# A change to a kernel

A Trainium2 kernel in Tile for eight cores. Each change is traced through the code before it is run; then its result is given, and at the end why.

## The inputs

From the reference program:

~~~python
kernel_name = 'mk_prb_d1_jaxref_r4_f24f47'
~~~

The reference program's inputs, by name, type and shape, before any split over the cores:

~~~text
L0_attn_x: bfloat16 [16, 1024, 256]
L0_attn_w_qkv: bfloat16 [768, 256]
L0_attn_b_qkv: bfloat16 [768]
L0_attn_w_out: bfloat16 [256, 256]
L0_attn_b_out: bfloat16 [256]
L0_ffn_base_w: bfloat16 [256, 256]
L0_ffn_base_b: bfloat16 [256]
L0_ffn_lora_A: bfloat16 [256, 8]
L0_ffn_lora_B: bfloat16 [8, 8, 256]
L0_ffn_router_w: bfloat16 [8, 256]
L0_ffn_router_b: bfloat16 [8]
~~~

## The kernel

This version passes the check below.

~~~python
from collections import deque
import ml_dtypes
import numpy as np
import concourse.bass as bass
from concourse import mybir
F32 = mybir.dt.float32
BF = mybir.dt.bfloat16
AF = mybir.ActivationFunctionType
ALU = mybir.AluOpType
AX = mybir.AxisListType
PSUM = bass.MemoryType.PSUM
T, D, H, DH = 1024, 256, 16, 16
NBLK = T // 128
SWAP32 = [i ^ 1 for i in range(32)]
def input_shard_spec():
    return {"L0_attn_x": (("core_a", "core_b", "hbm"), None, None)}
def _rope_tables():
    inv = (1.0 / 10000.0 ** (np.arange(0, DH, 2, dtype=np.float32) / np.float32(DH))).astype(np.float32)
    ang = np.arange(T, dtype=np.float32)[None, :] * inv[:, None]
    cos, sin = np.cos(ang), np.sin(ang)
    ct = np.zeros((128, T), np.float32)
    st = np.zeros((128, T), np.float32)
    for p in range(128):
        i = (p % DH) // 2
        ct[p] = cos[i]
        st[p] = -sin[i] if p % 2 == 0 else sin[i]
    return ct.astype(ml_dtypes.bfloat16), st.astype(ml_dtypes.bfloat16)
def head_of(g, i):
    t, v = g // 2, g % 2
    return 8 * t + 2 * i + v
class K:
    pass
def kernel(tc, ins, outs):
    nc = tc.nc
    out = outs[0]
    x = ins["L0_attn_x"]
    ct_np, st_np = _rope_tables()
    ct_d = nc.inline_tensor(ct_np, name="rope_cos")
    st_d = nc.inline_tensor(st_np, name="rope_sin")
    id_d = nc.inline_tensor(np.eye(128, dtype=np.float32).astype(ml_dtypes.bfloat16), name="ident")
    msk = np.zeros((128, 2), np.float32)
    for p in range(128):
        msk[p, (p // DH) % 2] = 1.0
    mk_d = nc.inline_tensor(msk, name="headmask")
    ET = mybir.EngineType
    with (
        tc.tile_pool(name="const", bufs=1) as cp,
        tc.tile_pool(name="work", bufs=2) as wp,
        tc.tile_pool(name="prp", bufs=3) as prp,
        tc.tile_pool(name="pp", bufs=7) as ppool,
        tc.tile_pool(name="psS", bufs=3, space=PSUM) as psS,
        tc.tile_pool(name="psA", bufs=1, space=PSUM) as psA,
        tc.tile_pool(name="psM", bufs=1, space=PSUM) as psM,
        nc.allow_low_precision(reason="bf16 activations"),
        tc.manual_schedule(engines={ET.PE, ET.Activation, ET.DVE, ET.Pool, ET.SP}),
    ):
        xs = cp.tile([128, 16, D], BF, name="xs")
        xv = x.rearrange("b (k p) f -> p (b k) f", p=128)
        wq_raw = cp.tile([128, 6, D], BF, name="wq_raw")
        wqv = ins["L0_attn_w_qkv"].rearrange("(t p) d -> p t d", p=128)
        ident = cp.tile([128, 128], BF, name="ident")
        ct = cp.tile([128, T], BF, name="ct")
        st = cp.tile([128, T], BF, name="st")
        hm = cp.tile([128, 2], F32, name="hm")
        bqk_b = cp.tile([128, 4], BF, name="bqk_b")
        bv = cp.tile([128, D], BF, name="bv")
        br = cp.tile([128, 8], BF, name="br")
        wo_raw = cp.tile([128, 2, D], BF, name="wo_raw")
        bw_raw = cp.tile([128, 2, D], BF, name="bw_raw")
        AR = cp.tile([128, 2, 16], BF, name="AR")
        rw_raw = cp.tile([8, D], BF, name="rw_raw")
        Bm_raw = cp.tile([64, D], BF, name="Bm_raw")
        bo2 = cp.tile([1, 2, D], BF, name="bo2")
        nc.gpsimd.memset(ident[:], 1.0)
        nc.gpsimd.affine_select(
            ident[:], ident[:], pattern=[[1, 128]], compare_op=ALU.is_equal, fill=0.0, base=0, channel_multiplier=-1
        )
        nc.sync.dma_start(out=xs[:, 0:2, :], in_=xv[:, 0:2, :])
        nc.scalar.dma_start(out=wq_raw[:, 0:4, :], in_=wqv[:, 0:4, :])
        nc.sync.dma_start(out=ct[:], in_=ct_d[:, :])
        with nc.allow_non_contiguous_dma(reason="tiny bias"):
            nc.scalar.dma_start(
                out=bqk_b[:], in_=ins["L0_attn_b_qkv"][0:512].rearrange("(t p) -> p t", p=128)
            )
        nc.sync.dma_start(out=st[:], in_=st_d[:, :])
        nc.scalar.dma_start(out=hm[:], in_=mk_d[:, :])
        nc.sync.dma_start(out=xs[:, 2:4, :], in_=xv[:, 2:4, :])
        nc.sync.dma_start(out=wq_raw[:, 4:6, :], in_=wqv[:, 4:6, :])
        nc.sync.dma_start(out=bv[:], in_=ins["L0_attn_b_qkv"][512:768].partition_broadcast(128))
        for c in range(1, 4):
            nc.sync.dma_start(out=xs[:, 4 * c : 4 * c + 4, :], in_=xv[:, 4 * c : 4 * c + 4, :])
        nc.sync.dma_start(out=wo_raw[:], in_=ins["L0_attn_w_out"].rearrange("(t p) d -> p t d", p=128))
        nc.sync.dma_start(out=bw_raw[:], in_=ins["L0_ffn_base_w"].rearrange("(t p) d -> p t d", p=128))
        nc.sync.dma_start(out=rw_raw[:], in_=ins["L0_ffn_router_w"][:, :])
        nc.sync.dma_start(out=AR[:, :, 0:8], in_=ins["L0_ffn_lora_A"].rearrange("(k p) r -> p k r", p=128))
        nc.sync.dma_start(out=Bm_raw[:], in_=ins["L0_ffn_lora_B"].rearrange("e r d -> (e r) d"))
        nc.sync.dma_start(out=br[:], in_=ins["L0_ffn_router_b"][:].partition_broadcast(128))
        nc.sync.dma_start(out=bo2[:, 0, :], in_=ins["L0_attn_b_out"][:].unsqueeze(0))
        nc.sync.dma_start(out=bo2[:, 1, :], in_=ins["L0_ffn_base_b"][:].unsqueeze(0))
        eps = 1e-5
        half = cp.tile([128, 4], F32, name="half")
        nc.gpsimd.memset(half[:], -0.5)
        B = []
        for b in range(2):
            k = K()
            k.xnT = cp.tile([128, 2, T], BF, name=f"xnT{b}")
            k.mv = cp.tile([128, 8, 2], F32, name=f"mv{b}")
            k.rstd = cp.tile([128, 8], F32, name=f"rstd{b}")
            k.KT = [cp.tile([128, T], BF, name=f"KT{b}{t}") for t in range(2)]
            k.Q = [[cp.tile([128, T], BF, name=f"Q{b}{t}{v}") for v in range(2)] for t in range(2)]
            k.V = cp.tile([128, 8, H, 32], BF, name=f"V{b}")
            k.zT = cp.tile([65, T], BF, name=f"zT{b}")
            k.pre = [None] * 2
            B.append(k)
        On = [cp.tile([128, 16, 32], BF, name=f"On{i}") for i in range(2)]
        mine = cp.tile([128, 16, D], BF, name="mine")
        every = cp.tile([128, 8, 16, D], BF, name="every")
        WT = cp.tile([128, 2, 768], BF, name="WT")
        WTs = cp.tile([128, 2, 512], BF, name="WTs")
        bqk = cp.tile([128, 4], F32, name="bqk")
        bqks = cp.tile([128, 4], F32, name="bqks")
        baseT = cp.tile([128, 2, D], BF, name="baseT")
        Wo = cp.tile([128, 4, D], BF, name="Wo")
        Bm = cp.tile([65, D], BF, name="Bm")
        wpad = cp.tile([128, 2, 4, 4, 32], BF, name="wpad")
        def ln_stats(b, js):
            k = B[b]
            for j in js:
                stt = wp.tile([128, 6], F32, name="bn")
                nc.vector.bn_stats(stt[:], xs[:, 8 * b + j, :])
                nc.vector.bn_aggr(k.mv[:, j, :], stt[:])
        def ln_rstd(b, j0, n):
            k = B[b]
            vs = wp.tile([128, 4], F32, name="vs")
            nc.gpsimd.tensor_scalar(vs[:, 0:n], k.mv[:, j0 : j0 + n, 1], eps, None, ALU.add)
            nc.gpsimd.tensor_tensor(k.rstd[:, j0 : j0 + n], vs[:, 0:n], half[:, 0:n], ALU.pow)
        def ln_apply(b, j, o):
            k = B[b]
            nc.vector.tensor_scalar(
                o, xs[:, 8 * b + j, :], k.mv[:, j, 0:1], k.rstd[:, j : j + 1], ALU.subtract, ALU.mult
            )
        def ln_seg(b, j0, n):
            k = B[b]
            xn = wp.tile([128, 4, D], BF, name="xn")
            ln_stats(b, range(j0, j0 + n // 2))
            yield 200 * n
            ln_stats(b, range(j0 + n // 2, j0 + n))
            ln_rstd(b, j0, n)
            yield 200 * n
            for j in range(n):
                ln_apply(b, j0 + j, xn[:, j, :])
            yield 260 * n
            for j1 in range(0, n, 2):
                ps = psM.tile([128, 2, 512], BF, name="M")
                for j in range(2):
                    for kt in range(2):
                        nc.tensor.transpose(
                            ps[:, kt, 128 * j : 128 * j + 128],
                            xn[:, j1 + j, 128 * kt : 128 * kt + 128],
                            ident[:],
                        )
                a = 128 * (j0 + j1)
                nc.vector.tensor_copy(k.xnT[:, :, a : a + 256], ps[:, :, 0:256])
                yield 600
        def qk_mm(b, j0, n, t, isk, swapped, p):
            k = B[b]
            col = 128 * t + (256 if isk else 0)
            w = WTs if swapped else WT
            for kt in range(2):
                nc.tensor.matmul(
                    p,
                    lhsT=w[:, kt, col : col + 128],
                    rhs=k.xnT[:, kt, 128 * j0 : 128 * (j0 + n)],
                    start=kt == 0,
                    stop=kt == 1,
                )
        def qk_seg(b, j0, n, t, isk):
            k = B[b]
            bi = (2 if isk else 0) + t
            sl = slice(128 * j0, 128 * (j0 + n))
            w = 128 * n
            p1 = psM.tile([128, 512], F32, name="M")
            qk_mm(b, j0, n, t, isk, False, p1[:, 0:w])
            t1 = wp.tile([128, 512], BF, name="t1")
            nc.vector.scalar_tensor_tensor(
                t1[:, 0:w], p1[:, 0:w], bqk[:, bi : bi + 1], ct[:, sl], ALU.add, ALU.mult
            )
            yield 200 * n
            p2 = psM.tile([128, 512], F32, name="M")
            qk_mm(b, j0, n, t, isk, True, p2[:, 0:w])
            t2 = wp.tile([128, 512], BF, name="t2")
            nc.vector.scalar_tensor_tensor(
                t2[:, 0:w], p2[:, 0:w], bqks[:, bi : bi + 1], st[:, sl], ALU.add, ALU.mult
            )
            if isk:
                nc.vector.tensor_tensor(k.KT[t][:, sl], t1[:, 0:w], t2[:, 0:w], ALU.add)
            else:
                nc.vector.tensor_tensor(t1[:, 0:w], t1[:, 0:w], t2[:, 0:w], ALU.add)
                for v in range(2):
                    nc.gpsimd.tensor_scalar(k.Q[t][v][:, sl], t1[:, 0:w], hm[:, v : v + 1], None, ALU.mult)
            yield 260 * n
        def v_pair(b, j0):
            k = B[b]
            ps = psM.tile([128, 2, D], F32, name="M")
            for jj in range(2):
                j = j0 + jj
                for kt in range(2):
                    nc.tensor.matmul(
                        ps[:, jj, :],
                        lhsT=k.xnT[:, kt, 128 * j : 128 * j + 128],
                        rhs=WT[:, kt, 512:768],
                        start=kt == 0,
                        stop=kt == 1,
                    )
            nc.vector.tensor_tensor(
                k.V[:, j0 : j0 + 2, :, 0:16],
                ps[:].rearrange("p j (h d) -> p j h d", h=H),
                bv[:].rearrange("p (h d) -> p h d", h=H).unsqueeze(1).broadcast_to([128, 2, H, DH]),
                ALU.add,
            )
            yield 750
        def prep_rest():
            nc.gpsimd.memset(wpad[:], 0.0)
            for g in range(4):
                t, v = g // 2, g % 2
                src = wo_raw[:].rearrange("p n (t i v d) -> p n t i v d", t=2, i=4, v=2)[:, :, t, :, v, :]
                nc.gpsimd.tensor_copy(wpad[:, :, g, :, 0:16], src)
            bps = psM.tile([128, 2, 512], BF, name="M")
            for kt in range(2):
                for n in range(2):
                    nc.tensor.transpose(
                        bps[:, kt, 128 * n : 128 * n + 128], bw_raw[:, n, 128 * kt : 128 * kt + 128], ident[:]
                    )
                nc.tensor.transpose(
                    bps[:, kt, 256:264], rw_raw[:, 128 * kt : 128 * kt + 128], ident[0:8, 0:8]
                )
            nc.vector.tensor_copy(baseT[:], bps[:, :, 0:256])
            nc.vector.tensor_copy(AR[:, :, 8:16], bps[:, :, 256:264])
            yield 800
            ops = psM.tile([128, 4, D], BF, name="M")
            for g in range(4):
                for n in range(2):
                    nc.tensor.transpose(
                        ops[:, g, 128 * n : 128 * n + 128],
                        wpad[:, n, g, :, :].rearrange("p i d -> p (i d)"),
                        ident[:],
                    )
            nc.vector.tensor_copy(Wo[:], ops[:])
            yield 1100
            nc.vector.tensor_scalar(Bm[0:64, :], Bm_raw[:], 2.0, None, ALU.mult)
            nc.vector.tensor_tensor(Bm[64:65, :], bo2[:, 0, :], bo2[:, 1, :], ALU.add)
            yield 400
        def ffn(b):
            k = B[b]
            ps = psM.tile([128, 8, 16], F32, name="M")
            for j in range(8):
                for kt in range(2):
                    nc.tensor.matmul(
                        ps[:, j, :],
                        lhsT=k.xnT[:, kt, 128 * j : 128 * j + 128],
                        rhs=AR[:, kt, :],
                        start=kt == 0,
                        stop=kt == 1,
                    )
            lg = wp.tile([128, 8, 8], F32, name="lg")
            mid = wp.tile([128, 8, 8], F32, name="mid")
            nc.vector.tensor_tensor(
                lg[:], ps[:, :, 8:16], br[:].unsqueeze(1).broadcast_to([128, 8, 8]), ALU.add
            )
            nc.vector.tensor_copy(mid[:], ps[:, :, 0:8])
            mx = wp.tile([128, 8], F32, name="mx")
            nc.vector.tensor_reduce(mx[:], lg[:], AX.X, ALU.max)
            nc.vector.tensor_tensor(lg[:], lg[:], mx[:].unsqueeze(2).broadcast_to([128, 8, 8]), ALU.subtract)
            yield 800
            ge = wp.tile([128, 8, 8], F32, name="ge")
            nc.scalar.activation(ge[:], lg[:], AF.Exp)
            yield 0
            yield 1700
            sm = wp.tile([128, 8], F32, name="sm")
            nc.vector.tensor_reduce(sm[:], ge[:], AX.X, ALU.add)
            nc.vector.reciprocal(sm[:], sm[:])
            gb = wp.tile([128, 8, 8], BF, name="gb")
            nc.vector.tensor_tensor(gb[:], ge[:], sm[:].unsqueeze(2).broadcast_to([128, 8, 8]), ALU.mult)
            z = wp.tile([128, 8, 64], BF, name="z")
            nc.vector.tensor_tensor(
                z[:].rearrange("p j (e r) -> p j e r", e=8),
                gb[:].unsqueeze(3).broadcast_to([128, 8, 8, 8]),
                mid[:].unsqueeze(2).broadcast_to([128, 8, 8, 8]),
                ALU.mult,
            )
            yield 1200
            zp = psM.tile([64, 1024], BF, name="M")
            for j in range(8):
                nc.tensor.transpose(zp[:, 128 * j : 128 * j + 128], z[:, j, :], ident[:])
            nc.vector.tensor_copy(k.zT[0:64, :], zp[:])
            yield 1100
            for j in range(8):
                ps = psM.tile([128, D], F32, name="M")
                tk = slice(128 * j, 128 * j + 128)
                for kt in range(2):
                    nc.tensor.matmul(
                        ps[:], lhsT=k.xnT[:, kt, tk], rhs=baseT[:, kt, :], start=kt == 0, stop=False
                    )
                nc.tensor.matmul(ps[:], lhsT=k.zT[:, tk], rhs=Bm[:], start=False, stop=True)
                if j % 4 == 0:
                    k.pre[j // 4] = prp.tile([128, 4, D], F32, name="pre")
                nc.vector.tensor_tensor(k.pre[j // 4][:, j % 4, :], ps[:], xs[:, 8 * b + j, :], ALU.add)
                yield 600
        def oproj(b, OT, j):
            k = B[b]
            ps = psM.tile([128, D], F32, name="M")
            off = 128 * (j % 4)
            for g in range(4):
                nc.tensor.matmul(
                    ps[:],
                    lhsT=OT[g][:, off : off + 128],
                    rhs=Wo[:, g, :],
                    start=g == 0,
                    stop=g == 3,
                )
            nc.vector.tensor_tensor(mine[:, 8 * b + j, :], ps[:], k.pre[j // 4][:, j % 4, :], ALU.add)
            yield 700
        ov = out.rearrange("(r b) (k p) f -> p r (b k) f", b=2, p=128)
        def send(cc, si, lo, n):
            inc = cc.remote_dma_broadcast_einops(
                every[:, :, lo : lo + n, :],
                mine[:, lo : lo + n, :],
                remote_sem=cc.sems[si],
                repeat="R p b f -> S p R b f",
            )
            cc.wait_inc(cc.sems[si], inc, acquire=[every[:, :, lo : lo + n, :]])
        def store(lo, n, engs):
            for r in range(8):
                engs[r % len(engs)].dma_start(out=ov[:, r, lo : lo + n, :], in_=every[:, r, lo : lo + n, :])
        misc = deque()
        done = set()
        budget = [0.0]
        def add(key, cost, gen):
            misc.append([key, cost, gen])
        def step():
            try:
                return next(misc[0][2])
            except StopIteration:
                done.add(misc.popleft()[0])
                return 0
        def pump(amount):
            budget[0] = min(budget[0] + amount, 1500.0)
            while misc and budget[0] > 0:
                budget[0] -= step()
        def need(keys):
            while misc and any(m[0] in keys for m in misc):
                step()
        def drain(gen):
            for _ in gen:
                pass
        def load():
            return sum(m[1] for m in misc)
        SEGS = [[(0, 2), (2, 2), (4, 4)], [(0, 4), (4, 4)]]
        def add_seg(b, j0, n, what):
            for it in what:
                if it == "ln":
                    add(("ln", b, j0), 660 * n + 300 * n, ln_seg(b, j0, n))
                elif it[0] == "v":
                    for jj in range(0, n, 2):
                        add(("v", b, j0), 750, v_pair(b, j0 + jj))
                else:
                    t = int(it[1])
                    add((it[0], b, j0, t), 460 * n, qk_seg(b, j0, n, t, it[0] == "k"))
        def keys_s(b, q0, w, t):
            r = []
            for j0, n in SEGS[b]:
                if 128 * j0 < q0 + w:
                    r.append(("k", b, j0, t))
                    if 128 * (j0 + n) > q0:
                        r.append(("q", b, j0, t))
            return r
        def keys_v(b, jmax):
            return [("v", b, j0) for j0, n in SEGS[b] if j0 <= jmax]
        def units(q0, w):
            pcs = []
            for j in range((q0 + w) // 128):
                qs = max(q0, 128 * j)
                pcs.append((j, qs - q0, q0 + w - qs))
            res = []
            rest = pcs[:]
            while rest:
                first = rest.pop(0)
                cur, tot = [first], first[2]
                for p in rest[:]:
                    if tot + p[2] <= 512:
                        cur.append(p)
                        tot += p[2]
                        rest.remove(p)
                co, lst = 0, []
                for (j, qo, ww) in cur:
                    lst.append((j, qo, co, ww))
                    co += ww
                res.append(lst)
            return res
        pend = deque()
        def flush_pv(n):
            while len(pend) > n:
                pend.popleft()()
        def normalize(acc, q0, w, OT, g):
            nb = w // 32
            t1 = wp.tile([128, 16, 32], F32, name="nt")
            nc.vector.transpose(t1[:, 0:nb, :].rearrange("p a b -> p (a b)"), acc[:, 0:w])
            rc = wp.tile([128, 16], F32, name="rc")
            nc.vector.reciprocal(rc[:, 0:nb], t1[:, 0:nb, 16])
            o = On[g % 2]
            nc.vector.tensor_tensor(
                o[:, 0:nb, 0:16],
                t1[:, 0:nb, 0:16],
                rc[:, 0:nb].unsqueeze(2).broadcast_to([128, nb, 16]),
                ALU.mult,
            )
            if g not in OT:
                OT[g] = wp.tile([128, 512], BF, name=f"OT{g}")
            lo = q0 % 512
            nc.vector.transpose(OT[g][:, lo : lo + w], o[:, 0:nb, :].rearrange("p a b -> p (a b)"))
        def group(b, q0, w, g, rate, OT):
            k = B[b]
            t, v = g // 2, g % 2
            need(keys_s(b, q0, w, t))
            spec = units(q0, w)
            accbox = []
            nun = len(spec)
            for ui, pieces in enumerate(spec):
                W = sum(p[3] for p in pieces)
                Ps = []
                for pr in range(2):
                    heads = (2 * pr, 2 * pr + 1)
                    s = psS.tile([128, 2, 512], F32, name="S")
                    for (j, qo, co, ww) in pieces:
                        for hi, i in enumerate(heads):
                            nc.tensor.matmul(
                                s[:, hi, co : co + ww],
                                lhsT=k.KT[t][32 * i : 32 * i + 32, 128 * j : 128 * j + 128],
                                rhs=k.Q[t][v][32 * i : 32 * i + 32, q0 + qo : q0 + qo + ww],
                                start=True,
                                stop=True,
                                tile_position=(32 * i, 0),
                            )
                    P = ppool.tile([128, 2, 512], BF, name="P")
                    nc.scalar.activation(P[:, :, 0:W], s[:, :, 0:W], AF.Exp, scale=0.25)
                    for (j, qo, co, ww) in pieces:
                        if 128 * j >= q0:
                            nc.gpsimd.affine_select(
                                P[:, :, co : co + 128],
                                P[:, :, co : co + 128],
                                pattern=[[0, 2], [1, 128]],
                                compare_op=ALU.is_ge,
                                fill=0.0,
                                base=0,
                                channel_multiplier=-1,
                            )
                    Ps.append(P)
                def pv(ui=ui, pieces=pieces, Ps=Ps):
                    if ui == 0:
                        accbox.append(psA.tile([128, 512], F32, name="A"))
                    acc = accbox[0]
                    for pi, (j, qo, co, ww) in enumerate(pieces):
                        for i in range(4):
                            h = head_of(g, i)
                            nc.tensor.matmul(
                                acc[32 * i : 32 * i + 32, qo : qo + ww],
                                lhsT=k.V[:, j, h, :],
                                rhs=Ps[i // 2][:, i % 2, co : co + ww],
                                start=ui == 0 and pi == 0,
                                stop=ui == nun - 1 and pi == len(pieces) - 1,
                                tile_position=(0, 32 * i),
                                skip_group_check=True,
                            )
                    if ui == nun - 1:
                        normalize(acc, q0, w, OT, g)
                pv.norm = ui == nun - 1
                pv.v = keys_v(b, max(p[0] for p in pieces))
                pend.append(pv)
                r = rate * W / 512.0
                if len(pend) > 2:
                    need(pend[0].v)
                    if not pend[0].norm:
                        pump(r / 2)
                        r = r / 2
                flush_pv(2)
                pump(r)
        k0 = B[0]
        ln_stats(0, range(2))
        ln_rstd(0, 0, 2)
        xn = wp.tile([128, 4, D], BF, name="xn")
        for j in range(2):
            ln_apply(0, j, xn[:, j, :])
        wps = psS.tile([128, 2, 1024], BF, name="S")
        def wt_transpose(ts):
            for t in ts:
                for kt in range(2):
                    nc.tensor.transpose(
                        wps[:, kt, 128 * t : 128 * t + 128], wq_raw[:, t, 128 * kt : 128 * kt + 128], ident[:]
                    )
        def wt_evac(t):
            def two(ap):
                return ap[:, :, 0:512].rearrange("p k (s c) -> p k s c", s=2)[:, :, :, 128 * t : 128 * t + 128]
            nc.scalar.copy(two(WT), two(wps))
            sv = two(wps).rearrange("p k s (a two) -> p k s a two", two=2)
            dv = two(WTs).rearrange("p k s (a two) -> p k s a two", two=2)
            for kt in range(2):
                nc.scalar.copy(dv[:, kt, :, :, 0], sv[:, kt, :, :, 1])
                nc.scalar.copy(dv[:, kt, :, :, 1], sv[:, kt, :, :, 0])
        wt_transpose((0, 2, 1, 3))
        wt_evac(0)
        nc.gpsimd.tensor_copy(bqk[:], bqk_b[:])
        nc.vector.stream_shuffle(bqks[:], bqk[:], SWAP32)
        nc.gpsimd.memset(k0.V[:, 0:2, :, 16:32], 1.0)
        xp = [psM.tile([128, 512], BF, name="M"), psA.tile([128, 512], BF, name="A")]
        for j in range(2):
            for kt in range(2):
                nc.tensor.transpose(
                    xp[kt][:, 128 * j : 128 * j + 128], xn[:, j, 128 * kt : 128 * kt + 128], ident[:]
                )
        nc.vector.tensor_copy(k0.xnT[:, 0, 0:256], xp[0][:, 0:256])
        nc.scalar.copy(k0.xnT[:, 1, 0:256], xp[1][:, 0:256])
        s1 = psS.tile([128, 2, 512], F32, name="S")
        s2 = psS.tile([128, 2, 512], F32, name="S")
        a1 = psA.tile([128, 512], F32, name="A")
        a2 = psM.tile([128, 512], F32, name="M")
        pq = (s1[:, 0, 0:256], s2[:, 0, 0:256])
        pk = (a1[:, 0:256], a2[:, 0:256])
        for isk, (p1, p2) in ((False, pq), (True, pk)):
            qk_mm(0, 0, 2, 0, isk, False, p1)
            qk_mm(0, 0, 2, 0, isk, True, p2)
        for isk, (p1, p2) in ((False, pq), (True, pk)):
            bi = 2 if isk else 0
            t1 = wp.tile([128, 512], BF, name="t1")
            t2 = wp.tile([128, 512], BF, name="t2")
            nc.vector.scalar_tensor_tensor(
                t1[:, 0:256], p1, bqk[:, bi : bi + 1], ct[:, 0:256], ALU.add, ALU.mult
            )
            nc.scalar.activation(t2[:, 0:256], p2, AF.Identity, bias=bqks[:, bi : bi + 1])
            nc.vector.tensor_tensor(t2[:, 0:256], t2[:, 0:256], st[:, 0:256], ALU.mult)
            if isk:
                nc.vector.tensor_tensor(k0.KT[0][:, 0:256], t1[:, 0:256], t2[:, 0:256], ALU.add)
            else:
                nc.vector.tensor_tensor(t1[:, 0:256], t1[:, 0:256], t2[:, 0:256], ALU.add)
                for v in range(2):
                    nc.gpsimd.tensor_scalar(
                        k0.Q[0][v][:, 0:256], t1[:, 0:256], hm[:, v : v + 1], None, ALU.mult
                    )
        wt_evac(1)
        wt_transpose((4, 5))
        nc.scalar.copy(WT[:, :, 512:768], wps[:, :, 512:768])
        for o in On:
            nc.gpsimd.memset(o[:], 0.0)
        nc.gpsimd.memset(k0.V[:, 2:8, :, 16:32], 1.0)
        with tc.collective(replica_groups=[list(range(8))], shared_outs=[every[:]], sems=5) as cc:
            def ndu(q0, w):
                return sum(sum(p[3] for p in u) for u in units(q0, w)) / 512.0 * 4
            def run_chunk(b, q0, w, OT, extra=0, hook=None):
                rate = (load() + extra) / ndu(q0, w)
                for g in range(4):
                    group(b, q0, w, g, rate, OT)
                    if hook is not None:
                        hook(g)
            def send_item(key, si, lo, n):
                def gen():
                    yield 2500
                    send(cc, si, lo, n)
                    store(lo, n, [nc.sync])
                    yield 0
                add(key, 2500, gen())
            OTs = [{} for _ in range(6)]
            add_seg(0, 0, 2, ["v", "k1", "q1"])
            add_seg(0, 2, 2, ["ln", "k0", "q0", "v"])
            run_chunk(0, 0, 256, OTs[0])
            add_seg(0, 2, 2, ["k1", "q1"])
            add_seg(0, 4, 4, ["ln", "k0", "q0"])
            run_chunk(0, 256, 256, OTs[0])
            for b in range(2):
                nc.gpsimd.memset(B[b].zT[64:65, :], 1.0)
            nc.gpsimd.memset(B[1].V[:, :, :, 16:32], 1.0)
            add_seg(0, 4, 4, ["v", "k1", "q1"])
            add_seg(1, 0, 4, ["ln"])
            add_seg(1, 4, 4, ["ln", "k0", "q0", "v"])
            add_seg(1, 0, 4, ["k0", "v"])
            add("prep", 2300, prep_rest())
            add(("ffn", 0), 11000, ffn(0))
            run_chunk(0, 512, 512, OTs[1], extra=-5000)
            add_seg(1, 0, 4, ["k1"])
            add_seg(1, 4, 4, ["k1", "q1"])
            for j in range(2):
                add(("o", 0, j), 700, oproj(0, OTs[0], j))
            for j in range(2, 4):
                add(("o", 0, j), 700, oproj(0, OTs[0], j))
            send_item(("s", 0), 0, 0, 4)
            def hook1(g):
                if g == 0:
                    for j in range(4, 8):
                        add(("o", 0, j), 700, oproj(0, OTs[1], j))
                    send_item(("s", 1), 1, 4, 4)
                    add(("ffn", 1), 11000, ffn(1))
                    add_seg(1, 0, 4, ["q0", "q1"])
            run_chunk(1, 512, 512, OTs[2], extra=19000, hook=hook1)
            def hook2(g):
                if g == 0:
                    for j in range(4, 8):
                        add(("o", 1, j), 700, oproj(1, OTs[2], j))
                    send_item(("s", 2), 2, 12, 4)
            run_chunk(1, 0, 384, OTs[3], extra=5300, hook=hook2)
            def hook3(g):
                if g == 0:
                    need([m[0] for m in misc])
                if g == 2:
                    for j in range(3):
                        drain(oproj(1, OTs[3], j))
                if g == 3:
                    send(cc, 3, 8, 3)
                    store(8, 3, [nc.sync])
            run_chunk(1, 384, 128, OTs[3], hook=hook3)
            flush_pv(0)
            drain(oproj(1, OTs[3], 3))
            send(cc, 4, 11, 1)
            store(11, 1, [nc.sync, nc.scalar])
~~~

## The check

Each version is built for the chip and then run in the instruction-level simulator with its race detector on. The run must end, and the outputs must be finite and agree with the reference within bounds. A version can fail by a data race, a semaphore race, a deadlock, NaN or inf, wrong values, a read of memory that it has not written, or a refusal by the build. The simulator fills memory that was never written with NaN and refuses most reads of bytes that still belong to an earlier tile. Tile gives a tile its slot at its first write; tiles of one tag take their slots in the order in which the code first writes them, while other ready work may be reordered; a deadlock over slots is found when the kernel is built.

## Change 1, to the kernel above

~~~diff
--- before.py
+++ after.py
@@ -1,4 +1,5 @@
 from collections import deque
+from contextlib import ExitStack
 import ml_dtypes
 import numpy as np
 import concourse.bass as bass
@@ -48,12 +49,19 @@
         tc.tile_pool(name="work", bufs=2) as wp,
         tc.tile_pool(name="prp", bufs=3) as prp,
         tc.tile_pool(name="pp", bufs=7) as ppool,
-        tc.tile_pool(name="psS", bufs=3, space=PSUM) as psS,
         tc.tile_pool(name="psA", bufs=1, space=PSUM) as psA,
-        tc.tile_pool(name="psM", bufs=1, space=PSUM) as psM,
+        ExitStack() as pstack,
         nc.allow_low_precision(reason="bf16 activations"),
         tc.manual_schedule(engines={ET.PE, ET.Activation, ET.DVE, ET.Pool, ET.SP}),
     ):
+        ps = K()
+        def open_psum(ns, nm):
+            pstack.close()
+            ps.S = pstack.enter_context(tc.tile_pool(name=f"psS{ns}", bufs=ns, space=PSUM))
+            ps.M = pstack.enter_context(tc.tile_pool(name=f"psM{nm}", bufs=nm, space=PSUM))
+        def mtile(shape, dt):
+            return ps.M.tile(shape, dt, name="M")
+        open_psum(2, 3)
         xs = cp.tile([128, 16, D], BF, name="xs")
         xv = x.rearrange("b (k p) f -> p (b k) f", p=128)
         wq_raw = cp.tile([128, 6, D], BF, name="wq_raw")
@@ -139,29 +147,32 @@
             nc.vector.tensor_scalar(
                 o, xs[:, 8 * b + j, :], k.mv[:, j, 0:1], k.rstd[:, j : j + 1], ALU.subtract, ALU.mult
             )
-        def ln_seg(b, j0, n):
+        def ln_seg(b, j0, n, early=False):
             k = B[b]
             xn = wp.tile([128, 4, D], BF, name="xn")
             ln_stats(b, range(j0, j0 + n // 2))
-            yield 200 * n
+            yield "d", 200 * n
             ln_stats(b, range(j0 + n // 2, j0 + n))
             ln_rstd(b, j0, n)
-            yield 200 * n
+            yield "d", 200 * n
+            for j in range(n // 2):
+                ln_apply(b, j0 + j, xn[:, j, :])
+            yield "d", 130 * n
+            for j in range(n // 2, n):
+                ln_apply(b, j0 + j, xn[:, j, :])
+            yield "d", 130 * n
+            pt = mtile([128, 2, 512], BF)
             for j in range(n):
-                ln_apply(b, j0 + j, xn[:, j, :])
-            yield 260 * n
-            for j1 in range(0, n, 2):
-                ps = psM.tile([128, 2, 512], BF, name="M")
-                for j in range(2):
-                    for kt in range(2):
-                        nc.tensor.transpose(
-                            ps[:, kt, 128 * j : 128 * j + 128],
-                            xn[:, j1 + j, 128 * kt : 128 * kt + 128],
-                            ident[:],
-                        )
-                a = 128 * (j0 + j1)
-                nc.vector.tensor_copy(k.xnT[:, :, a : a + 256], ps[:, :, 0:256])
-                yield 600
+                for kt in range(2):
+                    nc.tensor.transpose(
+                        pt[:, kt, 128 * j : 128 * j + 128], xn[:, j, 128 * kt : 128 * kt + 128], ident[:]
+                    )
+            dst = k.xnT[:, :, 128 * j0 : 128 * (j0 + n)]
+            if early:
+                nc.scalar.copy(dst, pt[:, :, 0 : 128 * n])
+            else:
+                nc.vector.tensor_copy(dst, pt[:, :, 0 : 128 * n])
+            yield "p", 0 if early else 280 * n
         def qk_mm(b, j0, n, t, isk, swapped, p):
             k = B[b]
             col = 128 * t + (256 if isk else 0)
@@ -174,19 +185,19 @@
                     start=kt == 0,
                     stop=kt == 1,
                 )
-        def qk_seg(b, j0, n, t, isk):
+        def qk_seg(b, j0, n, t, isk, early=False):
             k = B[b]
             bi = (2 if isk else 0) + t
             sl = slice(128 * j0, 128 * (j0 + n))
             w = 128 * n
-            p1 = psM.tile([128, 512], F32, name="M")
+            p1 = mtile([128, 512], F32)
             qk_mm(b, j0, n, t, isk, False, p1[:, 0:w])
             t1 = wp.tile([128, 512], BF, name="t1")
             nc.vector.scalar_tensor_tensor(
                 t1[:, 0:w], p1[:, 0:w], bqk[:, bi : bi + 1], ct[:, sl], ALU.add, ALU.mult
             )
-            yield 200 * n
-            p2 = psM.tile([128, 512], F32, name="M")
+            yield "p", 170 * n
+            p2 = mtile([128, 512], F32)
             qk_mm(b, j0, n, t, isk, True, p2[:, 0:w])
             t2 = wp.tile([128, 512], BF, name="t2")
             nc.vector.scalar_tensor_tensor(
@@ -197,16 +208,19 @@
             else:
                 nc.vector.tensor_tensor(t1[:, 0:w], t1[:, 0:w], t2[:, 0:w], ALU.add)
                 for v in range(2):
-                    nc.gpsimd.tensor_scalar(k.Q[t][v][:, sl], t1[:, 0:w], hm[:, v : v + 1], None, ALU.mult)
-            yield 260 * n
+                    if early:
+                        nc.scalar.activation(k.Q[t][v][:, sl], t1[:, 0:w], AF.Copy, scale=hm[:, v : v + 1])
+                    else:
+                        nc.vector.tensor_scalar(k.Q[t][v][:, sl], t1[:, 0:w], hm[:, v : v + 1], None, ALU.mult)
+            yield "p", 250 * n
         def v_pair(b, j0):
             k = B[b]
-            ps = psM.tile([128, 2, D], F32, name="M")
+            pt = mtile([128, 2, D], F32)
             for jj in range(2):
                 j = j0 + jj
                 for kt in range(2):
                     nc.tensor.matmul(
-                        ps[:, jj, :],
+                        pt[:, jj, :],
                         lhsT=k.xnT[:, kt, 128 * j : 128 * j + 128],
                         rhs=WT[:, kt, 512:768],
                         start=kt == 0,
@@ -214,18 +228,19 @@
                     )
             nc.vector.tensor_tensor(
                 k.V[:, j0 : j0 + 2, :, 0:16],
-                ps[:].rearrange("p j (h d) -> p j h d", h=H),
+                pt[:].rearrange("p j (h d) -> p j h d", h=H),
                 bv[:].rearrange("p (h d) -> p h d", h=H).unsqueeze(1).broadcast_to([128, 2, H, DH]),
                 ALU.add,
             )
-            yield 750
+            yield "p", 600
         def prep_rest():
             nc.gpsimd.memset(wpad[:], 0.0)
             for g in range(4):
                 t, v = g // 2, g % 2
                 src = wo_raw[:].rearrange("p n (t i v d) -> p n t i v d", t=2, i=4, v=2)[:, :, t, :, v, :]
                 nc.gpsimd.tensor_copy(wpad[:, :, g, :, 0:16], src)
-            bps = psM.tile([128, 2, 512], BF, name="M")
+            yield "d", 3000
+            bps = mtile([128, 2, 512], BF)
             for kt in range(2):
                 for n in range(2):
                     nc.tensor.transpose(
@@ -236,8 +251,8 @@
                 )
             nc.vector.tensor_copy(baseT[:], bps[:, :, 0:256])
             nc.vector.tensor_copy(AR[:, :, 8:16], bps[:, :, 256:264])
-            yield 800
-            ops = psM.tile([128, 4, D], BF, name="M")
+            yield "p", 400
+            ops = mtile([128, 4, D], BF)
             for g in range(4):
                 for n in range(2):
                     nc.tensor.transpose(
@@ -246,17 +261,17 @@
                         ident[:],
                     )
             nc.vector.tensor_copy(Wo[:], ops[:])
-            yield 1100
+            yield "p", 1100
             nc.vector.tensor_scalar(Bm[0:64, :], Bm_raw[:], 2.0, None, ALU.mult)
             nc.vector.tensor_tensor(Bm[64:65, :], bo2[:, 0, :], bo2[:, 1, :], ALU.add)
-            yield 400
+            yield "d", 400
         def ffn(b):
             k = B[b]
-            ps = psM.tile([128, 8, 16], F32, name="M")
+            pt = mtile([128, 8, 16], F32)
             for j in range(8):
                 for kt in range(2):
                     nc.tensor.matmul(
-                        ps[:, j, :],
+                        pt[:, j, :],
                         lhsT=k.xnT[:, kt, 128 * j : 128 * j + 128],
                         rhs=AR[:, kt, :],
                         start=kt == 0,
@@ -265,17 +280,16 @@
             lg = wp.tile([128, 8, 8], F32, name="lg")
             mid = wp.tile([128, 8, 8], F32, name="mid")
             nc.vector.tensor_tensor(
-                lg[:], ps[:, :, 8:16], br[:].unsqueeze(1).broadcast_to([128, 8, 8]), ALU.add
-            )
-            nc.vector.tensor_copy(mid[:], ps[:, :, 0:8])
+                lg[:], pt[:, :, 8:16], br[:].unsqueeze(1).broadcast_to([128, 8, 8]), ALU.add
+            )
+            nc.vector.tensor_copy(mid[:], pt[:, :, 0:8])
             mx = wp.tile([128, 8], F32, name="mx")
             nc.vector.tensor_reduce(mx[:], lg[:], AX.X, ALU.max)
             nc.vector.tensor_tensor(lg[:], lg[:], mx[:].unsqueeze(2).broadcast_to([128, 8, 8]), ALU.subtract)
-            yield 800
+            yield "p", 500
             ge = wp.tile([128, 8, 8], F32, name="ge")
             nc.scalar.activation(ge[:], lg[:], AF.Exp)
-            yield 0
-            yield 1700
+            yield "d", 1700
             sm = wp.tile([128, 8], F32, name="sm")
             nc.vector.tensor_reduce(sm[:], ge[:], AX.X, ALU.add)
             nc.vector.reciprocal(sm[:], sm[:])
@@ -288,38 +302,47 @@
                 mid[:].unsqueeze(2).broadcast_to([128, 8, 8, 8]),
                 ALU.mult,
             )
-            yield 1200
-            zp = psM.tile([64, 1024], BF, name="M")
+            yield "d", 800
+            zp = mtile([64, 1024], BF)
             for j in range(8):
                 nc.tensor.transpose(zp[:, 128 * j : 128 * j + 128], z[:, j, :], ident[:])
             nc.vector.tensor_copy(k.zT[0:64, :], zp[:])
-            yield 1100
-            for j in range(8):
-                ps = psM.tile([128, D], F32, name="M")
-                tk = slice(128 * j, 128 * j + 128)
-                for kt in range(2):
+            yield "p", 1100
+            for j2 in range(4):
+                pt = mtile([128, 2, D], F32)
+                for jj in range(2):
+                    j = 2 * j2 + jj
+                    tk = slice(128 * j, 128 * j + 128)
+                    for kt in range(2):
+                        nc.tensor.matmul(
+                            pt[:, jj, :], lhsT=k.xnT[:, kt, tk], rhs=baseT[:, kt, :], start=kt == 0, stop=False
+                        )
+                    nc.tensor.matmul(pt[:, jj, :], lhsT=k.zT[:, tk], rhs=Bm[:], start=False, stop=True)
+                if j2 % 2 == 0:
+                    k.pre[j2 // 2] = prp.tile([128, 4, D], F32, name="pre")
+                o = 2 * (j2 % 2)
+                nc.vector.tensor_tensor(
+                    k.pre[j2 // 2][:, o : o + 2, :], pt[:], xs[:, 8 * b + 2 * j2 : 8 * b + 2 * j2 + 2, :], ALU.add
+                )
+                yield "p", 640
+        def oproj(b, OT, j, n):
+            k = B[b]
+            pt = mtile([128, 2, D], F32)
+            o = j % 4
+            for jj in range(n):
+                off = 128 * (o + jj)
+                for g in range(4):
                     nc.tensor.matmul(
-                        ps[:], lhsT=k.xnT[:, kt, tk], rhs=baseT[:, kt, :], start=kt == 0, stop=False
+                        pt[:, jj, :],
+                        lhsT=OT[g][:, off : off + 128],
+                        rhs=Wo[:, g, :],
+                        start=g == 0,
+                        stop=g == 3,
                     )
-                nc.tensor.matmul(ps[:], lhsT=k.zT[:, tk], rhs=Bm[:], start=False, stop=True)
-                if j % 4 == 0:
-                    k.pre[j // 4] = prp.tile([128, 4, D], F32, name="pre")
-                nc.vector.tensor_tensor(k.pre[j // 4][:, j % 4, :], ps[:], xs[:, 8 * b + j, :], ALU.add)
-                yield 600
-        def oproj(b, OT, j):
-            k = B[b]
-            ps = psM.tile([128, D], F32, name="M")
-            off = 128 * (j % 4)
-            for g in range(4):
-                nc.tensor.matmul(
-                    ps[:],
-                    lhsT=OT[g][:, off : off + 128],
-                    rhs=Wo[:, g, :],
-                    start=g == 0,
-                    stop=g == 3,
-                )
-            nc.vector.tensor_tensor(mine[:, 8 * b + j, :], ps[:], k.pre[j // 4][:, j % 4, :], ALU.add)
-            yield 700
+            nc.vector.tensor_tensor(
+                mine[:, 8 * b + j : 8 * b + j + n, :], pt[:, 0:n, :], k.pre[j // 4][:, o : o + n, :], ALU.add
+            )
+            yield "p", 640
         ov = out.rearrange("(r b) (k p) f -> p r (b k) f", b=2, p=128)
         def send(cc, si, lo, n):
             inc = cc.remote_dma_broadcast_einops(
@@ -335,37 +358,41 @@
         misc = deque()
         done = set()
         budget = [0.0]
-        def add(key, cost, gen):
-            misc.append([key, cost, gen])
+        def add(key, gen):
+            misc.append([key, gen, None])
         def step():
+            m = misc[0]
             try:
-                return next(misc[0][2])
+                return next(m[1])
             except StopIteration:
                 done.add(misc.popleft()[0])
-                return 0
-        def pump(amount):
+                return None
+        def pump(np_, amount):
             budget[0] = min(budget[0] + amount, 1500.0)
-            while misc and budget[0] > 0:
-                budget[0] -= step()
+            while misc and budget[0] > 0 and np_ > 0:
+                r = step()
+                if r is None:
+                    continue
+                budget[0] -= r[1]
+                if r[0] == "p":
+                    np_ -= 1
         def need(keys):
             while misc and any(m[0] in keys for m in misc):
                 step()
         def drain(gen):
             for _ in gen:
                 pass
-        def load():
-            return sum(m[1] for m in misc)
         SEGS = [[(0, 2), (2, 2), (4, 4)], [(0, 4), (4, 4)]]
-        def add_seg(b, j0, n, what):
+        def add_seg(b, j0, n, what, early=False):
             for it in what:
                 if it == "ln":
-                    add(("ln", b, j0), 660 * n + 300 * n, ln_seg(b, j0, n))
+                    add(("ln", b, j0), ln_seg(b, j0, n, early))
                 elif it[0] == "v":
                     for jj in range(0, n, 2):
-                        add(("v", b, j0), 750, v_pair(b, j0 + jj))
+                        add(("v", b, j0), v_pair(b, j0 + jj))
                 else:
                     t = int(it[1])
-                    add((it[0], b, j0, t), 460 * n, qk_seg(b, j0, n, t, it[0] == "k"))
+                    add((it[0], b, j0, t), qk_seg(b, j0, n, t, it[0] == "k", early))
         def keys_s(b, q0, w, t):
             r = []
             for j0, n in SEGS[b]:
@@ -430,7 +457,7 @@
                 Ps = []
                 for pr in range(2):
                     heads = (2 * pr, 2 * pr + 1)
-                    s = psS.tile([128, 2, 512], F32, name="S")
+                    s = ps.S.tile([128, 2, 512], F32, name="S")
                     for (j, qo, co, ww) in pieces:
                         for hi, i in enumerate(heads):
                             nc.tensor.matmul(
@@ -476,21 +503,24 @@
                 pv.norm = ui == nun - 1
                 pv.v = keys_v(b, max(p[0] for p in pieces))
                 pend.append(pv)
-                r = rate * W / 512.0
                 if len(pend) > 2:
                     need(pend[0].v)
                     if not pend[0].norm:
-                        pump(r / 2)
-                        r = r / 2
-                flush_pv(2)
-                pump(r)
+                        pump(rate[0], rate[1])
+                        flush_pv(2)
+                    else:
+                        flush_pv(2)
+                        budget[0] -= rate[2]
+                        pump(rate[0], rate[1])
+                else:
+                    pump(rate[0], rate[1])
         k0 = B[0]
         ln_stats(0, range(2))
         ln_rstd(0, 0, 2)
         xn = wp.tile([128, 4, D], BF, name="xn")
         for j in range(2):
             ln_apply(0, j, xn[:, j, :])
-        wps = psS.tile([128, 2, 1024], BF, name="S")
+        wps = ps.S.tile([128, 2, 1024], BF, name="S")
         def wt_transpose(ts):
             for t in ts:
                 for kt in range(2):
@@ -511,7 +541,7 @@
         nc.gpsimd.tensor_copy(bqk[:], bqk_b[:])
         nc.vector.stream_shuffle(bqks[:], bqk[:], SWAP32)
         nc.gpsimd.memset(k0.V[:, 0:2, :, 16:32], 1.0)
-        xp = [psM.tile([128, 512], BF, name="M"), psA.tile([128, 512], BF, name="A")]
+        xp = [mtile([128, 512], BF), mtile([128, 512], BF)]
         for j in range(2):
             for kt in range(2):
                 nc.tensor.transpose(
@@ -519,12 +549,8 @@
                 )
         nc.vector.tensor_copy(k0.xnT[:, 0, 0:256], xp[0][:, 0:256])
         nc.scalar.copy(k0.xnT[:, 1, 0:256], xp[1][:, 0:256])
-        s1 = psS.tile([128, 2, 512], F32, name="S")
-        s2 = psS.tile([128, 2, 512], F32, name="S")
-        a1 = psA.tile([128, 512], F32, name="A")
-        a2 = psM.tile([128, 512], F32, name="M")
-        pq = (s1[:, 0, 0:256], s2[:, 0, 0:256])
-        pk = (a1[:, 0:256], a2[:, 0:256])
+        pq = [mtile([128, 512], F32)[:, 0:256] for _ in range(2)]
+        pk = [mtile([128, 512], F32)[:, 0:256] for _ in range(2)]
         for isk, (p1, p2) in ((False, pq), (True, pk)):
             qk_mm(0, 0, 2, 0, isk, False, p1)
             qk_mm(0, 0, 2, 0, isk, True, p2)
@@ -542,9 +568,7 @@
             else:
                 nc.vector.tensor_tensor(t1[:, 0:256], t1[:, 0:256], t2[:, 0:256], ALU.add)
                 for v in range(2):
-                    nc.gpsimd.tensor_scalar(
-                        k0.Q[0][v][:, 0:256], t1[:, 0:256], hm[:, v : v + 1], None, ALU.mult
-                    )
+                    nc.scalar.activation(k0.Q[0][v][:, 0:256], t1[:, 0:256], AF.Copy, scale=hm[:, v : v + 1])
         wt_evac(1)
         wt_transpose((4, 5))
         nc.scalar.copy(WT[:, :, 512:768], wps[:, :, 512:768])
@@ -552,70 +576,68 @@
             nc.gpsimd.memset(o[:], 0.0)
         nc.gpsimd.memset(k0.V[:, 2:8, :, 16:32], 1.0)
         with tc.collective(replica_groups=[list(range(8))], shared_outs=[every[:]], sems=5) as cc:
-            def ndu(q0, w):
-                return sum(sum(p[3] for p in u) for u in units(q0, w)) / 512.0 * 4
-            def run_chunk(b, q0, w, OT, extra=0, hook=None):
-                rate = (load() + extra) / ndu(q0, w)
+            def run_chunk(b, q0, w, OT, rate, hook=None):
                 for g in range(4):
                     group(b, q0, w, g, rate, OT)
                     if hook is not None:
                         hook(g)
             def send_item(key, si, lo, n):
                 def gen():
-                    yield 2500
+                    yield "d", 2500
                     send(cc, si, lo, n)
                     store(lo, n, [nc.sync])
-                    yield 0
-                add(key, 2500, gen())
-            OTs = [{} for _ in range(6)]
-            add_seg(0, 0, 2, ["v", "k1", "q1"])
-            add_seg(0, 2, 2, ["ln", "k0", "q0", "v"])
-            run_chunk(0, 0, 256, OTs[0])
-            add_seg(0, 2, 2, ["k1", "q1"])
-            add_seg(0, 4, 4, ["ln", "k0", "q0"])
-            run_chunk(0, 256, 256, OTs[0])
+                    yield "d", 0
+                add(key, gen())
+            OTs = [{} for _ in range(4)]
+            add_seg(0, 0, 2, ["v", "k1", "q1"], True)
+            add_seg(0, 2, 2, ["ln", "k0", "q0", "v"], True)
+            run_chunk(0, 0, 256, OTs[0], (2, 2500, 0))
+            add_seg(0, 2, 2, ["k1", "q1"], True)
+            add_seg(0, 4, 4, ["ln", "k0", "q0"], True)
+            run_chunk(0, 256, 256, OTs[0], (2, 2500, 0))
+            need(keys_s(0, 512, 512, 0))
+            open_psum(3, 1)
             for b in range(2):
                 nc.gpsimd.memset(B[b].zT[64:65, :], 1.0)
             nc.gpsimd.memset(B[1].V[:, :, :, 16:32], 1.0)
             add_seg(0, 4, 4, ["v", "k1", "q1"])
             add_seg(1, 0, 4, ["ln"])
-            add_seg(1, 4, 4, ["ln", "k0", "q0", "v"])
+            add_seg(1, 4, 4, ["ln", "k0", "q0"])
             add_seg(1, 0, 4, ["k0", "v"])
-            add("prep", 2300, prep_rest())
-            add(("ffn", 0), 11000, ffn(0))
-            run_chunk(0, 512, 512, OTs[1], extra=-5000)
+            add_seg(1, 4, 4, ["v"])
             add_seg(1, 0, 4, ["k1"])
             add_seg(1, 4, 4, ["k1", "q1"])
-            for j in range(2):
-                add(("o", 0, j), 700, oproj(0, OTs[0], j))
-            for j in range(2, 4):
-                add(("o", 0, j), 700, oproj(0, OTs[0], j))
+            add("prep", prep_rest())
+            add(("ffn", 0), ffn(0))
+            run_chunk(0, 512, 512, OTs[1], (1, 1400, 1000))
+            for j in (0, 2):
+                add(("o", 0, j), oproj(0, OTs[0], j, 2))
             send_item(("s", 0), 0, 0, 4)
             def hook1(g):
                 if g == 0:
-                    for j in range(4, 8):
-                        add(("o", 0, j), 700, oproj(0, OTs[1], j))
+                    for j in (4, 6):
+                        add(("o", 0, j), oproj(0, OTs[1], j, 2))
                     send_item(("s", 1), 1, 4, 4)
-                    add(("ffn", 1), 11000, ffn(1))
+                    add(("ffn", 1), ffn(1))
                     add_seg(1, 0, 4, ["q0", "q1"])
-            run_chunk(1, 512, 512, OTs[2], extra=19000, hook=hook1)
+            run_chunk(1, 512, 512, OTs[2], (1, 1400, 1000), hook=hook1)
             def hook2(g):
                 if g == 0:
-                    for j in range(4, 8):
-                        add(("o", 1, j), 700, oproj(1, OTs[2], j))
+                    for j in (4, 6):
+                        add(("o", 1, j), oproj(1, OTs[2], j, 2))
                     send_item(("s", 2), 2, 12, 4)
-            run_chunk(1, 0, 384, OTs[3], extra=5300, hook=hook2)
+            run_chunk(1, 0, 384, OTs[3], (1, 1400, 0), hook=hook2)
             def hook3(g):
                 if g == 0:
                     need([m[0] for m in misc])
                 if g == 2:
-                    for j in range(3):
-                        drain(oproj(1, OTs[3], j))
+                    drain(oproj(1, OTs[3], 0, 2))
+                    drain(oproj(1, OTs[3], 2, 1))
                 if g == 3:
                     send(cc, 3, 8, 3)
                     store(8, 3, [nc.sync])
-            run_chunk(1, 384, 128, OTs[3], hook=hook3)
+            run_chunk(1, 384, 128, OTs[3], (1, 1400, 0), hook=hook3)
             flush_pv(0)
-            drain(oproj(1, OTs[3], 3))
+            drain(oproj(1, OTs[3], 3, 1))
             send(cc, 4, 11, 1)
             store(11, 1, [nc.sync, nc.scalar])
~~~

### Trace

1. Hunks in order.
 - The imports gain `ExitStack`.
 - `psS` and `psM` become pools opened by `open_psum(ns, nm)`; `psA` stays.
 - `ln_seg` transposes into one `M` tile, with evacuation on ScalarE when `early`.
 - `qk_seg` moves the `Q` writes from Pool to ScalarE or VectorE.
 - `v_pair`, `prep_rest` and `ffn` use `mtile`; yields become tagged tuples. `ffn` and `oproj` handle two 128-row blocks per tile.
 - `pump(np_, amount)` limits the "p" steps of each call; `load()` goes.
 - `group` takes a fixed `rate` triple.
 - The prologue uses four `M` tiles in place of `s1`, `s2`, `a1`, `a2`.
 - The chunk schedule reorders `add_seg`, reopens PSUM before `run_chunk(0, 512, 512, ...)`, and replaces the adaptive rates with `(2, 2500, 0)`, `(1, 1400, 1000)` and `(1, 1400, 0)`.

2. PSUM space. An `S` tile is [128,2,512] F32, 4 KiB, two banks; an `M` tile is at most 2 KiB, one bank. First phase: 2·2 + 3 + 1 (`psA`) = 8. Second: 3·2 + 1 + 1 = 8. The Trainium skill gives 8 banks per partition, so both fit.

3. Does a suspended generator hold a tile of a closed pool? `need(keys_s(0, 512, 512, 0))` includes `("q", 0, 4, 0)`, which is the last item in `misc`, so the queue empties before `open_psum(3, 1)`. Of PSUM tiles, the pending `pv` closures hold only `psA`. Closed by the `need` line.

4. Prologue slots, `M` with three. `xp[0]`, `xp[1]` and `pq[0]` take slots 0 to 2. `pq[1]` waits for the VectorE copy of `xp[0]`, `pk[0]` for the ScalarE copy of `xp[1]`, and `pk[1]` for the `t1` read of `pq[0]`. That read needs only the first `qk_mm`, `bqk` and `ct`, and VectorE reaches it with no wait on `pk[1]`. No cycle. `wps` takes one of two `S` slots and is released by the ScalarE copies.

5. New operands. `AF.Copy` with `scale=hm[:, v : v + 1]` is a [128,1] pointer scale, which the Trainium skill's ScalarE page allows in general; `hm` is loaded before. In `oproj`, `pt[:, 0:n, :]` reads only the written halves, and the groups of `jj` run one after the other in the bank, so clearing bits by the second start leaves finished data alone. The transposes in `ln_seg` fill at most 512 BF columns per `kt`, 2 KiB in all. Legal.

6. `prp` has three slots and four `pre` tiles are made. The fourth, in `ffn(1)`, follows `o(0,0)` and `o(0,2)` in `misc`, so its predecessor's readers are already issued. Closed by queue order.

7. `OT{g}` lives in `wp` with `bufs=2`. `OTs[0]`, `OTs[1]` and `OTs[2]` are three successive tiles per tag. The first write of `OTs[2][0]` must follow the release of `OTs[0][0]`, whose readers are `oproj(0, OTs[0], 0, 2)` and `oproj(0, OTs[0], 2, 2)`. Question: are both issued before group 0 of `run_chunk(1, 512, 512, ...)` normalizes? Both sit behind `prep` and `ffn(0)` in `misc`; only `pump` reaches them, since `need` in that chunk asks for k, q and v keys that stand earlier.

8. Units for q0=512, w=512: j0 to j4 alone, [j5, j7], [j6], so seven per group and 28 pumps in the `OTs[1]` chunk. The group-0 norm of the next chunk is unit 7; it is flushed when group 1's second unit arrives, in the branch that calls `flush_pv(2)` before `pump`. So 28 + 8 = 36 pumps precede it.

9. Run the budget: cap 1500, +1400 per pump, −1000 before a norm pump, one "p" per pump. The starting value is forgotten once the cap is reached at pump 3.
 - P1, P2: two `v` (600 each). P3 to P6: `k1`, `q1` of (0,4), at 680 and 1000, leaving 500.
 - P7: 1500, ln(1,0) d800, d800 → −100. P8: 1300, 520, 520, p1120 → −860.
 - P9 (norm): −460, nothing. P10: 940, ln(1,4) 800, 800 → −660. P11: 740, 520, 520 → −300. P12: 1100, p1120 → −20.
 - P13 to P16: `k0`, `q0` of (1,4). P17, P18: `k0` of (1,0). P19 to P22: four `v`. P23 to P28: `k1` of (1,0), then `k1`, `q1` of (1,4); 500 left.
 The chunk ends with `prep` untouched. Any `need` at g=2 found its keys already done at P6.

10. Next chunk.
 - P29: 1500, `prep` d3000 → −1500. P30 (norm): −2500 + 1400 = −1100, nothing.
 - P31: 300, p400 → −100. P32: 1300, p1100 → 200.
 - P33: 1500, d400, then `ffn(0)` p500 → 600. P34: d1700 → −200.
 - P35: 1200, d800, p1100 → −700. P36: 700, first `j2` tile p640 → 60.
 At the next unit `flush_pv(2)` runs `normalize` for `OTs[2][0]`. Still in `misc`: three `j2` tiles of `ffn(0)`, then both `oproj` of `OTs[0]`. Neither reader has been issued.

11. Does this merely stall? `tc.manual_schedule` names PE, Activation, DVE, Pool and SP, so each of those engines keeps the code's order. VectorE stands at `nc.vector.transpose(OT[g][:, lo : lo + w], ...)`, waiting for a slot freed only by later PE matmuls. On PE, the second `ffn` tile (j2=1) can be written, since j2=0 was evacuated before. Its `nc.vector.tensor_tensor` into `k.pre` is behind the blocked transpose. The third tile (j2=2) needs the single `M` slot, so PE stops there, and the `oproj` matmuls come after it. VectorE waits for PE and PE for VectorE: a cycle.

12. Check against the earlier constants. In the passing code the rate there is (11000 + 5520 + 2800 + 2500 + 19000)/26 ≈ 1570 per full unit. The seven full units and one half give about 11800 before the norm. Work ahead of the last `oproj` of `OTs[0]` is about 3600 left of `ffn` + 5520 + 2100 ≈ 11200. That only just clears, so the old rates met this ordering and the fixed ones do not.

13. Remaining: the sends follow their `oproj` items in `misc`; hook3 drains everything at g=0, and `OTs[3][3]` is normalized by group 1's unit of the last chunk. These close.

14. Weighing: the one fault found is the slot cycle on `OT0`, fixed by issue order and independent of timing, and met at build. The unseen part is only how `manual_schedule` treats a blocked instruction; its name and engine set point to fixed order. The forecast is a deadlock over slots, found when the kernel is built.

Verdict before the run: it deadlocks (chance of passing: 8 in 100).

### Result

The version deadlocked.

~~~text
concourse.bass_interp.DeadlockException: Deadlock detected!
Tile OT0_1688 (needed by I-1689, InstStreamTranspose from kernel.py::447) is waiting for a slot of tag 'OT0' (without tag= or offset=, a tile's tag is its name) of pool 'work' (bufs=2); all of that tag's slots are held by OT0_367, OT0_998.
Tile M_1708 (needed by I-1709, InstMatmult from kernel.py::317) is waiting for a slot of tag 'M' (without tag= or offset=, a tile's tag is its name) of pool 'psM1' (bufs=1); all of that tag's slots are held by M_1690.
If the tiles on a line above must be live at the same time, raise bufs= for their tag or give some of them another tag.
Core 0, ins I-1697, InstTensorTensor from kernel.py::324 deadlocked waiting for instruction I-1689, InstStreamTranspose from kernel.py::447 to start in instruction I-1697
Core 0, ins I-1710, InstMatmult from kernel.py::317 deadlocked waiting for instruction I-1709, InstMatmult from kernel.py::317 to start in instruction I-1710
Core 0, ins I-1711, InstMatmult from kernel.py::320 deadlocked waiting for instruction I-1710, InstMatmult from kernel.py::317 to start in instruction I-1711
Core 0, ins I-1712, InstMatmult from kernel.py::317 deadlocked waiting for instruction I-1711, InstMatmult from kernel.py::320 to start in instruction I-1712
Core 0, ins I-1713, InstMatmult from kernel.py::317 deadlocked waiting for instruction I-1711, InstMatmult from kernel.py::320 to start in instruction I-1713
Core 0, ins I-1713, InstMatmult from kernel.py::317 deadlocked waiting for instruction I-1712, InstMatmult from kernel.py::317 to start in instruction I-1713
Core 0, ins I-1714, InstMatmult from kernel.py::320 deadlocked waiting for instruction I-1711, InstMatmult from kernel.py::320 to start in instruction I-1714
Core 0, ins I-1714, InstMatmult from kernel.py::320 deadlocked waiting for instruction I-1713, InstMatmult from kernel.py::317 to start in instruction I-1714
[cut]
~~~

## Trying a fix

Steps 7, 10 and 11 found it: OT0_1688, wanted by I-1689, finds OT0_367 and OT0_998 holding both slots, while M_1708 waits on M_1690 in front of the oproj reads. One cure with this queue is to issue both oproj items of OTs[0] before group 1's second unit flushes the norm of group 0; hook1 at g=0 is the last hook before it.

~~~diff
--- before.py
+++ after.py
@@ -616,4 +616,5 @@
             def hook1(g):
                 if g == 0:
+                    need([("o", 0, 0), ("o", 0, 2)])
                     for j in (4, 6):
                         add(("o", 0, j), oproj(0, OTs[1], j, 2))
~~~

The need call issues the rest of ffn(0) and both readers of OTs[0] before OTs[2][0] is written. No memory is added. The next reuse, OTs[3] over OTs[1], should also close: from budget -700, both oproj items of OTs[1] are issued by the fifth pump after the hook. The fourth pre tile still follows its readers. The remaining risk is a race or value fault after the old stopping point, above all around the reopened PSUM pools. Chance of passing: 85 in 100.

The patched version passed the check.

The run confirms that issuing both readers of `OTs[0]` in `hook1` ends the slot cycle, and it shows no second fault; the patched version was not run on a chip. The patch cures the fault. It gives up spreading four `j2` tiles and two `oproj` items over later units. `OTs[3]` gets no guard of its own: its order rests on the queue's order and a later `need`, not on the rates, so a reordering of the `misc` items should recheck it.

## Why change 1 failed

The rule comes from Tile's slot handling and the fixed engine order: while both slots of a two-slot tag are held, a third tile starts only after every use of one of the two holders, so the uses of at least one of them must not wait for something that stands behind the third tile's first write. Here the `oproj` matmuls stand on PE behind a matmul whose `M` slot only VectorE can free, and VectorE is held at that first write; issuing them before it, as the fix does, breaks the cycle. Before the change, the load-based rate issued the last `oproj` of `OTs[0]` in time by a small margin.

On a chip. The build stops while the instructions are being ordered, so no program exists and nothing reaches a chip.

The trace in hindsight. Steps 8 to 11 decided it, and they hold, as does the comparison in step 12. Step 11 rested on a guess that `tc.manual_schedule` keeps code order; the message bears it out here.

Step 13 left the `OTs[3]` slots unexamined. They close: `need` for `("q", 1, 0, 0)` in the 384 chunk drains past both readers of `OTs[1]`, and in the patched version the pumps reach them earlier. The trace named no second fault, and the patched version met none.

To carry over. When a change fixes the rate at which queued work is interleaved on in-order engines, count the steps issued before each reuse of a tag's slot, and check that every reader of the tile to be displaced is issued before the new tile's first write, or else waits for nothing that stands behind that write. The prologue shows the second case: the `t1` read of `pq[0]` is issued after the matmul that first writes `pk[1]` into its slot, and VectorE reaches that read without waiting for `pk[1]`.
